# A change to a kernel

A Trainium2 kernel in raw Bass. Each change is traced through the code before it is run; then its result is given, and at the end why.

## The inputs

From the reference program:

~~~python
kernel_name = 'mk_gps_d1_gnn_r8_9fde68'
~~~

The reference program's inputs, by name, type and shape:

~~~text
x: float32 [6250, 256]
src: int32 [200000]
dst: int32 [200000]
edge_weight: float32 [200000]
L0_mix_W_qk: float32 [2, 256, 256]
L0_mix_b_qk: float32 [2, 256]
L0_mix_W_v: float32 [256, 256]
L0_mix_b_v: float32 [256]
L0_mix_gamma: float32 [256]
L0_mix_beta: float32 [256]
L0_ffn_router_w: float32 [8, 256]
L0_ffn_w1: float32 [8, 256, 256]
L0_ffn_b1: float32 [8, 256]
L0_ffn_w2: float32 [8, 256, 256]
L0_ffn_b2: float32 [8, 256]
~~~

## The kernel

This version passes the check below. Parts that the changes do not touch are left out, as marked.

~~~python
from contextlib import ExitStack
import concourse.bass as bass
from concourse import mybir
import numpy as np
F32 = mybir.dt.float32
BF16 = mybir.dt.bfloat16
I32 = mybir.dt.int32
U32 = mybir.dt.uint32
ALU = mybir.AluOpType
ACT = mybir.ActivationFunctionType
AX = mybir.AxisListType
P = 128
N = 6250
D = 256
KC = D // P
E = 200000
NEXP = 8
NXT = (2 * N + NEXP * (P - 1)) // P
EPS = 1e-5
GT = 4
GROUP = GT * P
NG = N // GROUP
TAIL = N - NG * GROUP
NT = NG * GT + 1
NB = NT
NQ = 7
GN, DN = 3, 4
CB = GN + DN
NCH = NQ * CB
REAL = (35, 35, 34, 30, 30, 30, 30)
LP, SP2 = 18, 15
HP = LP // 2
COLS = GN * 2 * LP + DN * 2 * SP2
# ... lines 34 to 45 left out
class Stage:
# ... lines 47 to 53 left out
    def sb(self, name, shape, dt=F32):
        return self.ctx.enter_context(self.nc.sbuf_tensor(f"{self.name}_{name}", shape, dt))
    def ps(self, name, shape, dt=F32):
        return self.ctx.enter_context(self.nc.psum_tensor(f"{self.name}_{name}", shape, dt))
    def sem(self, name):
        return self.ctx.enter_context(self.nc.semaphore(f"{self.name}_{name}"))
def wait_then_pass(eng, sem, value, passed):
    if isinstance(value, int):
        if value > 0:
            eng.wait_ge(sem, value)
        return
    eng.wait_ge(sem, value)
# ... lines 66 to 74 left out
class Bins:
    NV = 5
    NE = DN + GN + 1
    HALVES = 2 * CB
    HOTS = CB + sum(r % 2 for r in REAL)
# ... lines 80 to 89 stand in the diff
    KEEP_AT = BIN_AT + 4
    ROWS_AT = KEEP_AT + 4 * (GN - 1) + 1
    LAST_AT = KEEP_AT + 4 * (CB - 1)
    assert LAST_AT < NB
    LINKS = 1 + LP + 2 + 2 + 1 + CB + 1
    def __init__(self, nc, st, above, iota49, iota128, ident, low_i):
        self.nc, self.above, self.iota49, self.iota128, self.ident, self.low_i = nc, above, iota49, iota128, ident, low_i
        NV, NE = self.NV, self.NE
# ... lines 98 to 111 left out
        self.onehot = st.sb("onehot", [P, LP, CB, NB, 2], BF16)
        RH = st.sb("RH", [P, 2 * HP * NV * NB * 2], BF16)
        self.R = RH[:, :].rearrange("p (j t v b h) -> p j t v b h", j=2, t=HP, v=NV, b=NB)
# ... lines 115 to 121 stand in the diff
        self.SL = SL[:, :].rearrange("p (j t s h) -> p j t s h", j=2, t=HP, s=P)
        self.spare = SL[:, :].bitcast(F32)
# ... lines 124 to 133 stand in the diff
        self.src_i = BH[:, 0:2 * ET].bitcast(I32)
        self.dst_i = BH[:, 2 * ET:4 * ET].bitcast(I32)
# ... lines 136 to 141 stand in the diff
        self.w_left = st.sem("w_left")
        self.pe_c = st.sem("pe_c")
# ... lines 144 to 153 left out
        self.low_ready = st.sem("low_ready")
        self.weighted_done = st.sem("weighted_done")
        self.links, self.count = 0, 0
# ... lines 157 to 160 left out
        self.mm = self.base[0]
# ... lines 162 to 173 left out
    def of_pairs(a, q, k, first, to):
        at = q * COLS + (k * 2 * LP if k < GN else GN * 2 * LP + (k - GN) * 2 * SP2) + 2 * first
        return a[:, at:at + 2 * (to - first)].rearrange("p (t a h) -> p t a h", a=1, h=2)\
            .to_broadcast([P, to - first, NB, 2])
# ... lines 178 to 183 stand in the diff
            self.nc.scalar.copy(self.w1b[:, :], self.ew).then_inc(self.w_cast, 1)
        else:
            act.wait_ge(self.w_left, n)
            self.nc.scalar.copy((self.w2b, self.w3b)[n - 1][:, :], self.rest).then_inc(self.w_cast, 1)
# ... lines 188 to 195 left out
    def link(self, dve, ins):
        self.count += 1
        ins.then_inc(self.c, 1)
        dve.wait_ge(self.c, self.count)
    def dve_consts(self, dve):
# ... lines 201 to 207 stand in the diff
        self.link(dve, last)
# ... lines 209 to 229 left out
    def pe_bounds(self, pe):
# ... lines 231 to 233 left out
        nc.tensor.transpose(self.mm[0:NCH, P:2 * P], self.cmax[:, :], self.ident[:, :]).then_inc(self.pe_c, 1)
    def dve_bounds(self, dve):
        nc = self.nc
        dve.wait_ge(self.pe_c, 1)
# ... lines 238 to 244 left out
    def pe_spread(self, pe):
        pe.wait_ge(self.c, self.BOUNDED)
        self.nc.tensor.matmul(self.mm[:, 0:NCH], self.ones_f[:, :], self.diag[:, :], start=True, stop=True)\
            .then_inc(self.pe_c, 1)
    def dve_relate(self, dve):
        nc = self.nc
        assert self.count == self.BOUNDED, self.count
        dve.wait_ge(self.pe_c, 2)
        nc.vector.tensor_copy(self.low_i[:, :], self.mm[0:1, 0:NCH]).then_inc(self.low_ready, 1)
# ... lines 254 to 263 left out
    def pe_share(self, pe, q, n):
# ... lines 265 to 280 left out
        if 0 <= s < self.HALVES:
            k, part_ = divmod(s, 2)
            a, b = self.half(k, part_)
            if late == 0:
                pe.wait_ge(self.half_made, q * self.HALVES + s + 1)
                if part_ == 0:
                    if q * CB + k >= 2:
                        pe.wait_ge(self.kept, q * CB + k - 1)
# ... lines 289 to 304 left out
    def next_link(self, dve, q, ins):
        self.links += 1
        ins.then_inc(self.chain, 1)
        dve.wait_ge(self.chain, q * self.LINKS + self.links)
    def dve_share(self, dve, q, n):
        nc, onehot, before = self.nc, self.onehot, self.before
# ... lines 311 to 330 left out
        if self.CHAIN_AT <= n < self.BASE_AT:
            for t in range((n - self.CHAIN_AT) * self.LINKS_A_STEP, min((n - self.CHAIN_AT + 1) * self.LINKS_A_STEP, LP)):
                w = CB if t < SP2 else GN
                self.next_link(dve, q, nc.vector.tensor_tensor(before[:, t + 1, 0:w, :, :], before[:, t, 0:w, :, :],
# ... lines 335 to 341 stand in the diff
                                            self.base[i][:, 0:CB * NB])
            self.next_link(dve, q, ins)
            for a, b, end in ((0, GN, LP), (GN, CB, SP2)):
                ins = nc.vector.tensor_tensor(self.total[:, a:b, :], before[:, end, a:b, :, 1],
# ... lines 346 to 350 left out
        if self.SLOT_AT <= n < self.HALF_AT:
            late, part_ = divmod(n - self.SLOT_AT, 2)
            cut = SP2 // 2
            for a, b, w in ((0, cut, CB),) if part_ == 0 else ((cut, SP2, CB), (SP2, LP, GN)):
# ... lines 355 to 360 left out
                ins = nc.vector.tensor_tensor(piece, piece, other, op)
# ... lines 362 to 384 left out
        if n == self.ROWS_AT:
            dve.wait_ge(self.kept, q * CB + GN)
            if q > 0:
                dve.wait_ge(self.rows_taken, q)
            lows = self.lowb[:, q * CB:q * CB + GN].rearrange("p (a c) -> p a c", a=1)
# ... lines 390 to 403 stand in the diff
ROWS = [[P] * GT] * NG + [[TAIL]]
def norm_stage(nc, x, W_k, b_k, src_t, dst_t, ew_t, xn_dram, xnT_dram, keyT, gmax, ident, bins):
# ... lines 406 to 408 left out
    with Stage(nc, "ln") as st:
# ... lines 410 to 423 left out
        keyed = st.sem("keyed")
# ... lines 425 to 438 left out
        evacuated = st.sem("evacuated")
# ... lines 440 to 446 stand in the diff
                def load(g):
# ... lines 448 to 470 left out
            def _(pool):
                pool.dma_start(wk[:, :, :], W_k.rearrange("(c p) e -> p c e", p=P)).then_inc(w_in, 16)
                with nc.allow_non_contiguous_dma(reason="one column per feature block"):
                    pool.dma_start(bk[:, :], b_k.rearrange("(c p) -> p c", p=P)).then_inc(w_in, 16)
                bins.pool_parts(pool)
            @block.vector
            def _(dve):
# ... lines 478 to 615 left out
def mix_stage(nc, x, W_q, b_q, W_v, b_v, gamma, beta, xn_dram, xnT_dram, h, keyT, gmax, ident, bins):
    PB = 3
    U = 2 * NG + 1
    with Stage(nc, "mix") as st:
# ... lines 620 to 660 left out
        pe_c = st.sem("pe_c")
# ... lines 662 to 668 left out
        W_LOADS = 6
# ... lines 670 to 676 stand in the diff
        xnT_view = xnT_dram.rearrange("(c p) n -> p c n", p=P)
        def tiles_of(u):
            return ROWS[u // 2][2 * (u % 2):2 * (u % 2) + 2]
        with nc.Block() as block:
            @block.sync
            def _(sp):
                def load_xn(g):
# ... lines 684 to 687 left out
                    sp.dma_start(dst, node_view(xn_dram, g, ROWS[g])).then_inc(xn_in[g % 2], 16)
# ... lines 689 to 694 left out
                        sp.dma_start(dst[:, :], src.rearrange("(c p) -> p c", p=P)).then_inc(w_in, 16)
# ... lines 696 to 701 stand in the diff
                    w, r = sum(ROWS[g]), ROWS[g][0]
# ... lines 703 to 710 left out
            def _(pe):
                bins.pe_bounds(pe)
                def turn(u):
# ... lines 714 to 717 left out
                    for i, r in enumerate(tiles_of(u)):
                        at = (2 * (u % 2) + i) * P
# ... lines 720 to 827 left out
            def _(pool):
                pool.wait_ge(exped, NG + 1)
                pool.wait_ge(c, FINAL)
                for g in range(NG + 1):
                    n, r = len(ROWS[g]), ROWS[g][0]
                    pool.wait_ge(xq_done, g + 1)
                    if n == GT:
                        out, a, b = h[:, g * GT:(g + 1) * GT, :], xg[:, g % 2, :, :], \
                            qbias[:, :].rearrange("p (a d) -> p a d", a=1).to_broadcast([P, GT, D])
                    else:
                        out, a, b = h[:r, g * GT, :], xg[:r, g % 2, 0, :], qbias[:r, :]
                    nc.gpsimd.tensor_tensor(out, a, b, ALU.add).then_inc(h_done, 1)
            @block.vector
            def _(dve):
# ... lines 842 to 863 left out
                def link(ins):
                    links[0] += 1
                    ins.then_inc(c, 1)
                    dve.wait_ge(c, links[0])
# ... lines 868 to 907 left out
                dve.wait_ge(pe_c, 3)
# ... lines 909 to 926 left out
def edge_stage(nc, xn_dram, sum_dram, low_i, flag, h, ident, iota128, bins, router_w, rwT, logits, hn_dram):
    with Stage(nc, "edge") as st:
        NE, AHEAD = bins.NE, 5
        recb, recd, scale = bins.recb, bins.recd, bins.scale
        most1 = st.sb("most1", [P, 1])
        row_i = st.sb("row_i", [P, 2, NB * GN], I32)
# ... lines 933 to 946 stand in the diff
        hnb = bins.spare[:, 0:HB * D].rearrange("p (j d) -> p j d", j=HB)
        at = HB * D
        hnT = bins.spare[:, at:at + 2 * D].rearrange("p (j k r) -> p j k r", j=2, k=KC)
# ... lines 950 to 955 left out
        at += 2 * HB
        std, rstd = (bins.spare[:, at + i * HB:at + (i + 1) * HB] for i in range(2))
        at += 2 * HB
# ... lines 959 to 965 stand in the diff
        c = st.sem("c")
        hot_done = st.sem("hot_done")
        weighted_done = bins.weighted_done
        gathered = [st.sem(f"gathered{j}") for j in range(AHEAD)]
        a_done = st.sem("a_done")
        a_kept = st.sem("a_kept")
        stepped = st.sem("stepped")
        summed = st.sem("summed")
# ... lines 974 to 988 left out
        with nc.Block() as block:
            @block.sync
            def _(sp):
# ... lines 992 to 1000 stand in the diff
                    sp.dma_start(node_view(sum_dram, g, ROWS[g]), src).then_inc(h_saved[g % 4], 16)
                load_windows(1)
                for q in range(2, NQ):
                    sp.wait_ge(stepped, (q - 1) * NB)
                    load_windows(q)
                sp.wait_ge(bins.half_binned, NQ * bins.HALVES)
# ... lines 1007 to 1014 left out
            def _(pool):
                for q in range(NQ):
                    pool.wait_ge(bins.rows_ready, q + 1)
                    nc.gpsimd.tensor_copy(row_i[:, q % 2, :], bins.next_rows[:, :, :].rearrange("p b c -> p (b c)"))\
                        .then_inc(bins.rows_taken, 1)
                    pool.wait_ge(bins.rows_taken, q + 1)
                    for b in range(NB):
                        t = q * NB + b
                        if t >= AHEAD:
                            pool.wait_ge(stepped, t - AHEAD + 1)
                        for i in range(GN):
                            pool.indirect_dma_start(
                                out=G[:, t % AHEAD, i, :], out_offset=None, in_=xn_dram,
                                in_offset=bass.IndirectOffsetOnAxis(ap=row_i[:, q % 2, b * GN + i:b * GN + i + 1],
                                                                    axis=0)).then_inc(gathered[t % AHEAD], 16)
            @block.tensor
            def _(pe):
# ... lines 1032 to 1046 left out
                def route(b):
                    if b == 2:
                        pe.wait_ge(bins.decoded, NQ)
                        pe.wait_ge(rw_in, 16)
                        for k in range(KC):
                            last = nc.tensor.transpose(tp[0][:, k * NEXP:(k + 1) * NEXP], rws[:, k * P:(k + 1) * P],
                                                       ident[0:NEXP, 0:NEXP])
                        last.then_inc(rw_turned, 1)
                    if b == 5:
                        pe.wait_ge(rw_out, 1)
                    if 0 <= b - 5 < NT:
                        turn(b - 5)
                    if 0 <= b - 7 < NT:
                        score(b - 7)
                def products(q, b):
                    t = q * NB + b
                    j = t % 2
                    rb = t % AHEAD
                    pe.wait_ge(weighted_done, t + 1)
                    if t >= 2:
                        pe.wait_ge(a_kept, t - 1)
                    for i in range(DN):
                        last = nc.tensor.matmul(ap[j][:, i * P:(i + 1) * P], row_hots[:, j, i, :],
                                                weighted[:, j, GN + i, :], start=True, stop=True)
                    last.then_inc(a_done, 1)
                    if q + 1 < NQ:
# ... lines 1073 to 1086 stand in the diff
                    pe.wait_ge(win_in[q % 2], (q // 2 + 1) * 16 * DN)
                    for b in range(NB):
                        products(q, b)
                        if q + 1 == NQ and b == 0:
                            pe.wait_ge(flag_in, 1)
                            nc.tensor.transpose(mm[0:1, 0:P], most1[:, :], ident[:, :])
                            nc.tensor.transpose(mm[0:1, P:P + NCH], bins.span[:, :], ident[0:NCH, 0:NCH]).then_inc(bounds, 1)
# ... lines 1094 to 1096 left out
            def _(act):
                def keep(q, b):
                    t = q * NB + b
                    j = t % 2
                    act.wait_ge(a_done, t + 1)
                    if t >= 2:
                        act.wait_ge(stepped, t - 1)
                    nc.scalar.copy(A[:, j, :, :].rearrange("p c s -> p (c s)"), ap[j][:, :]).then_inc(a_kept, 1)
                def weigh(q, b):
                    t = q * NB + b
                    act.wait_ge(hot_done, t + 1)
                    if t >= 2:
# ... lines 1109 to 1115 stand in the diff
                    act.wait_ge(var_done, 2 * t + 2)
                    if t >= HB:
# ... lines 1118 to 1127 left out
                def route(b):
                    if b == 2:
                        act.wait_ge(rw_turned, 1)
                        nc.scalar.copy(rwT[:, :, :].rearrange("p c e -> p (c e)"), tp[0][:, 0:KC * NEXP]).then_inc(rw_out, 1)
                    if 0 <= b - 3 < NT:
                        root(b - 3)
                    if 0 <= b - 6 < NT:
                        turn_out(b - 6)
# ... lines 1136 to 1150 left out
            def _(dve):
                def one_hots(q, b):
                    t = q * NB + b
                    if t >= 2:
                        dve.wait_ge(a_done, t - 1)
                        dve.wait_ge(weighted_done, t - 1)
# ... lines 1157 to 1168 stand in the diff
                    if q == 0 and b % GT == 0:
# ... lines 1170 to 1176 stand in the diff
                    nc.vector.bn_stats(stats[0:r, t % 2, :], h[0:r, t, :]).then_inc(var_done, 1)
                    dve.wait_ge(var_done, 2 * t + 1)
                    nc.vector.bn_aggr(mv[0:r, t % HB, :], stats[0:r, t % 2, :]).then_inc(var_done, 1)
                def normalise(t):
# ... lines 1181 to 1187 left out
                    nc.vector.tensor_scalar(hnb[0:r, t % HB, :], h[0:r, t, :], mv[0:r, t % HB, 0:1],
                                            rstd[0:r, t % HB:t % HB + 1], ALU.subtract, ALU.mult).then_inc(hn_done, 1)
                    dve.wait_ge(hn_done, t + 1)
                    nc.vector.tensor_tensor(h[0:r, t, :], h[0:r, t, :], hnb[0:r, t % HB, :], ALU.add).then_inc(h_done, 1)
                def route(b):
                    if b == 0:
# ... lines 1194 to 1199 stand in the diff
                        normalise(b - 4)
                one_hots(0, 0)
                for q in range(NQ):
# ... lines 1203 to 1244 stand in the diff
        dst_i = st.sb("dst_i", [P, ET], I32)
# ... lines 1246 to 1286 left out
        passed = {e: st.sem(f"passed_{e}") for e in ("sp", "pool", "pe", "dve")}
# ... lines 1288 to 1375 left out
                        def link(ins):
                            k[0] += 1
                            ins.then_inc(c, 1)
                            wait_then_pass(dve, c, t * STEP + k[0], passed["dve"])
# ... lines 1380 to 1406 left out
                        def link(ins):
                            k[0] += 1
                            ins.then_inc(normed, 1)
                            wait_then_pass(dve, normed, t * NORM + k[0], passed["dve"])
# ... lines 1411 to 1427 left out
def ffn_stage(nc, logits, w1, b1, w2, b2, h, ident, above, iota8, iota128, hn_dram, ys_dram, b2p_dram, out):
    with Stage(nc, "ffn") as st:
# ... lines 1430 to 1433 left out
        order = st.sb("order", [P, NXT])
        number = st.sb("number", [P, NT])
# ... lines 1436 to 1447 left out
def route_block(nc, logits, share, place, expert, order, number, b1, w2, b2, b1T, w2s, b2e, b2p, wx_in, bias_in, b2p_dram,
                above, iota8, iota128,
                ident):
    NE = NT * NEXP
    with Stage(nc, "route") as st:
# ... lines 1453 to 1457 left out
        total = st.sb("total", [P, NT])
# ... lines 1459 to 1468 left out
        rank = st.sb("rank", [P, NT, NEXP])
        n_i = st.sb("n_i", [P, NEXP], I32)
        tiles = st.sb("tiles", [P, NEXP])
        tend = st.sb("tend", [P, NEXP])
        first = st.sb("first", [P, NEXP])
# ... lines 1474 to 1484 stand in the diff
        ones_f = st.sb("ones_f", [P, P])
        b2q = st.sb("b2q", [NEXP, 3, D], BF16)
# ... lines 1487 to 1492 stand in the diff
        act_c = st.sem("act_c")
        pool_c = st.sem("pool_c")
        pe_c = st.sem("pe_c")
        def over_e(a):
# ... lines 1497 to 1503 stand in the diff
            def _(act):
                act.wait_ge(c, SHIFTED)
                nc.scalar.activation(prob[:, :, :], prob[:, :, :], ACT.Exp).then_inc(act_c, 1)
                act.wait_ge(wx_in, 64)
                nc.scalar.copy(b2q[:, 0, :], b2e[:, :]).then_inc(act_c, 1)
                for k in range(2):
                    act.wait_ge(pool_c, NUMBERED + k + 1)
                    nc.scalar.copy(b2q[:, k + 1, :], b2r[:, k, :]).then_inc(act_c, 1)
            @block.sync
            def _(sp):
                sp.dma_start(b2e[:, :], b2).then_inc(wx_in, 16)
                sp.dma_start(w2s[:, :, :, :], w2.rearrange("e (c p) f -> p e c f", p=P)).then_inc(wx_in, 16)
                with nc.allow_non_contiguous_dma(reason="one column per hidden block and expert"):
                    for k in range(KC):
                        sp.dma_start(b1T[:, k, :], b1[:, k * P:(k + 1) * P].rearrange("e p -> p e")).then_inc(wx_in, 16)
                sp.wait_ge(act_c, EXPED + 3)
                sp.dma_start(b2p_dram.rearrange("k (e f) -> e k f", f=D), b2q[:, :, :]).then_inc(bias_in, 16)
                sp.wait_ge(bias_in, 16)
                sp.dma_start(b2p[:, :, :].rearrange("k e f -> k (e f)"), b2p_dram).then_inc(bias_in, 16)
            @block.gpsimd
            def _(pool):
                pool.iota(number_i[:, :], [[P, NT]], base=0, channel_multiplier=1).then_inc(pool_c, 1)
                for k in range(2):
                    pool.wait_ge(act_c, EXPED + k + 1)
                    if k:
                        pool.wait_ge(pool_c, NUMBERED + 1)
                    nc.gpsimd.tensor_tensor(b2r[:, k, :], b2r[:, 0, :] if k else b2e[:, :], b2q[:, k, :],
                                            ALU.subtract).then_inc(pool_c, 1)
                pool.wait_ge(c, COUNTED)
                pool.affine_select(out=cnt[:, :, :], in_=cnt[:, :, :], compare_op=ALU.is_ge, fill=0.0, base=N - 1,
                                   pattern=[[-P, NT], [0, NEXP]], channel_multiplier=-1).then_inc(pool_c, 1)
            @block.tensor
            def _(pe):
                pe.wait_ge(c, CAST)
# ... lines 1538 to 1543 stand in the diff
            @block.vector
            def _(dve):
                v = nc.vector
                n = [0]
                def link(ins):
                    n[0] += 1
                    ins.then_inc(c, 1)
                    dve.wait_ge(c, n[0])
# ... lines 1552 to 1582 left out
                dve.wait_ge(pe_c, 1)
# ... lines 1584 to 1590 left out
                link(v.tensor_scalar_add(n_i[:, :], cum[:, NT - 1, :], float(P - 1)))
                link(v.tensor_single_scalar(n_i[:, :], n_i[:, :], 7, op=ALU.arith_shift_right))
                link(v.tensor_copy(tiles[:, :], n_i[:, :]))
# ... lines 1594 to 1625 stand in the diff
    T2 = (NT + 1) // 2
    PIECES = [(k, a, b) for k in range(2) for a, b in ((0, T2 // 2), (T2 // 2, T2))]
    with Stage(nc, "list") as st:
        own = st.sb("own", [P, 2])
# ... lines 1630 to 1639 left out
        at = st.sb("at", [P, 2, T2, NXT, 2], BF16)
        value = st.sb("value", [P, 2, T2, 2, NXT, 2], BF16)
        rows = st.sb("rows", [P, 2, T2, P, 2], BF16)
# ... lines 1643 to 1654 stand in the diff
                                                value[:r, k, t // 2, :, :, t % 2].rearrange("p v c -> p (v c)"),
                                                start=n == 0 and t == 0, stop=n == len(PIECES) - 1 and t == NT - 1)
                last.then_inc(summed, 1)
            @block.vector
            def _(dve):
                v = nc.vector
                n = [0]
                def link(ins):
                    n[0] += 1
                    ins.then_inc(c, 1)
                    dve.wait_ge(c, n[0])
# ... lines 1666 to 1679 left out
                def over_pairs(x, a, b):
                    return x[:, :, :].rearrange("p (a c) h -> p a c h", a=1).to_broadcast([P, b - a, x.shape[1], 2])
                for k, a, b in PIECES:
# ... lines 1683 to 1689 stand in the diff
                link(v.tensor_copy(low[:, :], listed[:, NXT:2 * NXT]))
                link(v.scalar_tensor_tensor(found[:, :], listed[:, 0:NXT], float(2 * P), low[:, :], ALU.mult, ALU.add))
# ... lines 1692 to 1695 left out
def expert_block(nc, hn_dram, ys_dram, w1, b1T, w2s, b2p, wx_in, bias_in, token, target, expert, share, number, iota128, h,
                 out, ident):
    AHEAD = 7
# ... lines 1699 to 1703 left out
    with Stage(nc, "exp") as st:
# ... lines 1705 to 1727 left out
        pe_c = st.sem("pe_c")
# ... lines 1729 to 1738 left out
        passed = {e: st.sem(f"passed_{e}") for e in ("sp",)}
        both = ys_dram.rearrange("(n k) d -> n (k d)", k=2)
# ... lines 1741 to 1873 left out
                def link(ins):
                    n[0] += 1
                    ins.then_inc(c, 1)
                    dve.wait_ge(c, n[0])
# ... lines 1878 to 1915 left out
    xn_dram = nc.dram_tensor("xn_scratch", [N, D], F32).ap()
# ... lines 1917 to 1921 left out
        ident = st.sb("ident", [P, P])
# ... lines 1923 to 1926 left out
        iota128 = st.sb("iota128", [P, P])
        iota49 = st.sb("iota49", [P, NB], BF16)
        iota_i = st.sb("iota_i", [P, P], I32)
        flag = st.sb("flag", [1, 1], I32)
        low_i = st.sb("low_i", [1, NCH], I32)
# ... lines 1932 to 1967 left out
    columns, at = [], 0
# ... lines 1969 to 1971 left out
        spare = np.repeat(tiles[at + k - 1:at + k], wide - k, axis=0)
# ... lines 1973 to 1996 left out
~~~

## The check

Each version is built for the chip and then run in the instruction-level simulator with its race detector on. The run must end, and the outputs must be finite and agree with the reference within bounds. A version can fail by a data race, a semaphore race, a deadlock, NaN or inf, wrong values, a read of memory that it has not written, or a refusal by the build. The simulator fills memory that was never written with NaN and refuses most reads of bytes that still belong to an earlier tile.

## Change 1, to the kernel above

~~~diff
--- before.py
+++ after.py
@@ -80,10 +80,11 @@
     HOT_AT = 0
     HOT_STEPS = 4
     CHAIN_AT = HOT_AT + HOT_STEPS
-    LINKS_A_STEP = 5
+    LINKS_A_STEP = 4
     CHAIN_STEPS = -(-LP // LINKS_A_STEP)
     BASE_AT = CHAIN_AT + CHAIN_STEPS
-    SLOT_AT = BASE_AT + 1
+    START_AT = BASE_AT + 1
+    SLOT_AT = START_AT + 1
     SLOT_STEPS = 4
     HALF_AT = SLOT_AT + SLOT_STEPS
     BIN_AT = HALF_AT + 2
@@ -115,7 +116,7 @@
         BH = st.sb("BH", [P, (LP + 1) * CB * NB * 2], BF16)
         self.before = BH[:, :].rearrange("p (t c b h) -> p t c b h", t=LP + 1, c=CB, b=NB)
         self.start = st.sb("start", [P, CB, NB, 2], BF16)
-        self.total = st.sb("total", [P, CB, NB], BF16)
+        self.total = RH[:, 0:CB * NB].rearrange("p (c b) -> p c b", c=CB)
         self.slot = st.sb("slot", [P, LP, CB, 2], BF16)
         self.most = st.sb("most", [P, NQ])
         SL = st.sb("SL", [P, 2 * HP * P * 2], BF16)
@@ -124,10 +125,10 @@
         self.raw = st.sb("raw", [P, CB, NV, NB])
         self.ones_f = self.raw[0:NCH, 0, :, :].rearrange("p v b -> p (v b)")[:, 0:P]
         self.diag = self.raw[0:NCH, 0, :, :].rearrange("p v b -> p (v b)")[:, P:P + NCH]
-        self.recb = st.sb("recb", [P, NB, NE], BF16)
-        self.recd = st.sb("recd", [P, NB, DN])
-        self.scale = st.sb("scale", [P, NB, CB])
-        self.part = st.sb("part", [P, CB, NB])
+        self.recb = st.sb("recb", [P, 2, NB, NE], BF16)
+        self.recd = st.sb("recd", [P, 2, NB, DN], BF16)
+        self.scale = st.sb("scale", [P, 2, NB, CB])
+        self.part = self.spare[:, 0:CB * NB].rearrange("p (k b) -> p k b", k=CB)
         self.next_rows = st.sb("next_rows", [P, NB, GN], I32)
         self.iota128b = st.sb("iota128b", [P, P, 2], BF16)
         self.iota49b = st.sb("iota49b", [P, NB, 2], BF16)
@@ -136,6 +137,8 @@
         self.ew = RH[:, 0:2 * ET].bitcast(F32)
         self.rest = RH[:, 2 * ET:4 * ET].bitcast(F32)
         self.dst_f = SL[:, 0:2 * ET].bitcast(F32)
+        self.win0 = st.sb("win0", [P, DN, D])
+        self.win_in = [st.sem(f"win_in{j}") for j in range(2)]
         self.e_in = st.sem("e_in")
         self.c = st.sem("c")
         self.w_cast = st.sem("w_cast")
@@ -178,6 +181,11 @@
     def sp_load(self, sp, src_t, dst_t, ew_t):
         for d, x in ((self.src_i, src_t), (self.dst_i, dst_t), (self.ew, ew_t)):
             sp.dma_start(d, x).then_inc(self.e_in, 16)
+    def sp_windows(self, sp, xn_dram):
+        sp.wait_ge(self.low_ready, 1)
+        for i in range(DN):
+            first = sp.value_load(self.low_i[0:1, GN + i:GN + i + 1], min_val=0, max_val=N - P)
+            sp.dma_start(self.win0[:, i, :], xn_dram[bass.ds(first, P), :]).then_inc(self.win_in[0], 16)
     def act_parts(self, act, n):
         if n == 0:
             act.wait_ge(self.e_in, 48)
@@ -201,7 +209,7 @@
         nc = self.nc
         nc.vector.memset(self.ones[:, :], 1.0)
         nc.vector.memset(self.ones_f[:, :], 1.0)
-        nc.vector.memset(self.recb[:, :, self.NE - 1:self.NE], 0.0)
+        nc.vector.memset(self.recb[:, :, :, self.NE - 1:self.NE], 0.0)
         for i in range(2):
             nc.vector.tensor_copy(self.iota128b[:, :, i], self.iota128[:, :])
             last = nc.vector.tensor_copy(self.iota49b[:, :, i], self.iota49[:, :])
@@ -335,7 +343,7 @@
                                                                onehot[:, t, 0:w, :, :], ALU.add))
             if n == self.BASE_AT - 1:
                 dve.sem_inc(self.counted, 1)
-        if n == self.SLOT_AT:
+        if n == self.START_AT:
             dve.wait_ge(self.based, q + 1)
             for i in range(2):
                 ins = nc.vector.tensor_copy(self.start[:, :, :, i].rearrange("p c b -> p (c b)"),
@@ -390,14 +398,14 @@
             nc.vector.tensor_tensor(self.next_rows[:, :, :], self.raw[:, 0:GN, 1, :].rearrange("p k b -> p b k"),
                                     lows.to_broadcast([P, NB, GN]), ALU.add).then_inc(self.rows_ready, 1)
     def dve_decode(self, dve, q):
-        nc, raw = self.nc, self.raw
+        nc, raw, d = self.nc, self.raw, q % 2
         dve.wait_ge(self.kept, (q + 1) * CB)
-        if q > 0:
-            dve.wait_ge(self.weighted_done, q * NB)
+        if q > 1:
+            dve.wait_ge(self.weighted_done, (q - 1) * NB)
         self.next_link(dve, q, nc.vector.tensor_tensor(self.part[:, :, :], raw[:, :, 2, :], raw[:, :, 3, :], ALU.add))
-        nc.vector.tensor_copy(self.recb[:, :, 0:CB], raw[:, :, 0, :].rearrange("p k b -> p b k"))
-        nc.vector.tensor_copy(self.recd[:, :, :], raw[:, GN:CB, 1, :].rearrange("p k b -> p b k"))
-        nc.vector.tensor_tensor(self.scale[:, :, :], self.part[:, :, :].rearrange("p k b -> p b k"),
+        nc.vector.tensor_copy(self.recb[:, d, :, 0:CB], raw[:, :, 0, :].rearrange("p k b -> p b k"))
+        nc.vector.tensor_copy(self.recd[:, d, :, :], raw[:, GN:CB, 1, :].rearrange("p k b -> p b k"))
+        nc.vector.tensor_tensor(self.scale[:, d, :, :], self.part[:, :, :].rearrange("p k b -> p b k"),
                                 raw[:, :, 4, :].rearrange("p k b -> p b k"), ALU.add).then_inc(self.decoded, 1)
         dve.wait_ge(self.decoded, q + 1)
         assert self.links == self.LINKS, self.links
@@ -440,7 +448,7 @@
         xnT_view = xnT_dram.rearrange("(c p) n -> p c n", p=P)
         PIECES = {3: [("list", 0), ("list", 1)], 4: [("list", 2), ("list", 3)], 5: [("list", 4)], 6: [("bin", 0)],
                   7: [("bin", 1)], 8: [("bin", 2)], 9: [("bin", 3)], 10: [("bin", 4)], 11: [("bin", 5)],
-                  12: [("bin", 6), ("bin", 7)]}
+                  12: [("bin", 6), ("bin", 7), ("bin", 8)]}
         with nc.Block() as block:
             @block.sync
             def _(sp):
@@ -670,7 +678,7 @@
         SUMS, FINAL = 4, 14
         FIRST = Bins.BASE_AT
         order = list(range(FIRST, NB))
-        IN_SUMS = {u: [order.pop(0) for _ in range(2 if u in (5, 10, 15) else 1)] for u in range(U)}
+        IN_SUMS = {u: [order.pop(0) for _ in range(2 if u in (2, 5, 10, 15) else 1)] for u in range(U)}
         IN_CHAIN = [[order.pop(0) for _ in range(k)] for k in (1, 2, 1, 2)]
         IN_MIX = {g: order[g:g + 1] for g in range(NG + 1)}
         assert sorted(sum(IN_SUMS.values(), []) + sum(IN_CHAIN, []) + sum(IN_MIX.values(), [])) == list(range(FIRST, NB))
@@ -696,6 +704,7 @@
                 sp.dma_start(bv[:, :], b_v.rearrange("(a e) -> a e", a=1)).then_inc(w_in, 16)
                 for g in range(2, NG + 1):
                     load_xn(g)
+                bins.sp_windows(sp, xn_dram)
                 sp.wait_ge(p_turned, U)
                 sp.wait_ge(p_used, U)
                 for g in range(NG + 1):
@@ -933,14 +942,16 @@
         row = st.sb("row", [1, 3])
         bad = st.sb("bad", [1, 3])
         bad1 = st.sb("bad1", [1, 1])
-        win = st.sb("win", [P, 2 * DN, D])
+        win = [bins.win0, st.sb("win1", [P, DN, D])]
         hots = st.sb("hots", [P, 2, NE // 2, P, 2], BF16)
         row_hots = st.sb("row_hots", [P, 2, DN, P])
         weighted = st.sb("weighted", [P, 2, CB, P])
         A = st.sb("A", [P, 2, DN, P])
         G = st.sb("G", [P, AHEAD, GN, D])
         ap = [st.ps(f"ap{j}", [P, DN * P]) for j in range(2)]
-        op = [st.ps(f"op{j}", [P, D]) for j in range(2)]
+        OB = 4
+        op_banks = [st.ps(f"op{j}", [P, 2 * D]) for j in range(2)]
+        op = [op_banks[j % 2][:, j // 2 * D:(j // 2 + 1) * D] for j in range(OB)]
         mm = bins.mm
         LASTQ = NQ - 1
         HB = 4
@@ -959,7 +970,7 @@
         eps = bins.spare[:, at:at + 1]
         tp = bins.bp_all
         scores = bins.base[1][:, 0:NT * NEXP].rearrange("p (t e) -> p t e", e=NEXP)
-        win_in = [st.sem(f"win_in{j}") for j in range(2)]
+        win_in = bins.win_in
         h_saved = [st.sem(f"h_saved{j}") for j in range(4)]
         flag_in = st.sem("flag_in")
         bounds = st.sem("bounds")
@@ -992,9 +1003,10 @@
                 def load_windows(q):
                     for i in range(DN):
                         first = sp.value_load(low_i[0:1, q * CB + GN + i:q * CB + GN + i + 1], min_val=0, max_val=N - P)
-                        sp.dma_start(win[:, q % 2 * DN + i, :], xn_dram[bass.ds(first, P), :]).then_inc(win_in[q % 2], 16)
-                load_windows(0)
+                        sp.dma_start(win[q % 2][:, i, :], xn_dram[bass.ds(first, P), :]).then_inc(win_in[q % 2], 16)
                 for g in range(NG + 1):
+                    if g >= 3:
+                        sp.wait_ge(stepped, (g - 2) * GT)
                     if g >= 4:
                         sp.wait_ge(h_saved[g % 4], 16 * (g // 4))
                     src = h[:, g * GT:(g + 1) * GT, :] if g < NG else h[0:TAIL, g * GT, :]
@@ -1073,14 +1085,14 @@
                         bins.pe_share(pe, q + 1, b)
                     else:
                         route(b)
-                    if t >= 2:
-                        pe.wait_ge(summed, t - 1)
+                    if t >= OB:
+                        pe.wait_ge(summed, t - OB + 1)
                     pe.wait_ge(gathered[rb], (t // AHEAD + 1) * 16 * GN)
                     for i in range(GN):
-                        nc.tensor.matmul(op[j][:, :], weighted[:, j, i, :], G[:, rb, i, :], start=i == 0, stop=False)
+                        nc.tensor.matmul(op[t % OB][:, :], weighted[:, j, i, :], G[:, rb, i, :], start=i == 0, stop=False)
                     pe.wait_ge(a_kept, t + 1)
                     for i in range(DN):
-                        last = nc.tensor.matmul(op[j][:, :], A[:, j, i, :], win[:, q % 2 * DN + i, :], start=False,
+                        last = nc.tensor.matmul(op[t % OB][:, :], A[:, j, i, :], win[q % 2][:, i, :], start=False,
                                                 stop=i == DN - 1)
                     last.then_inc(stepped, 1)
                 for q in range(NQ):
@@ -1109,7 +1121,7 @@
                         act.wait_ge(stepped, t - 1)
                     for i in (*range(GN, CB), *range(GN)):
                         last = nc.scalar.activation(weighted[:, t % 2, i, :], hots[:, t % 2, i // 2, :, i % 2], ACT.Copy,
-                                                    scale=scale[:, b, i:i + 1])
+                                                    scale=scale[:, q % 2, b, i:i + 1])
                     last.then_inc(weighted_done, 1)
                 def root(t):
                     r = rows_of(t)
@@ -1157,12 +1169,12 @@
                     nc.vector.tensor_tensor(
                         hots[:, t % 2, :, :, :],
                         bins.iota128b[:, :, :].rearrange("p (a s) h -> p a s h", a=1).to_broadcast([P, NE // 2, P, 2]),
-                        recb[:, b, :].rearrange("p (t a h) -> p t a h", a=1, h=2).to_broadcast([P, NE // 2, P, 2]),
+                        recb[:, q % 2, b, :].rearrange("p (t a h) -> p t a h", a=1, h=2).to_broadcast([P, NE // 2, P, 2]),
                         ALU.is_equal)
                     nc.vector.tensor_tensor(
                         row_hots[:, t % 2, :, :],
                         iota128[:, :].rearrange("p (a s) -> p a s", a=1).to_broadcast([P, DN, P]),
-                        recd[:, b, :].rearrange("p (c a) -> p c a", a=1).to_broadcast([P, DN, P]),
+                        recd[:, q % 2, b, :].rearrange("p (c a) -> p c a", a=1).to_broadcast([P, DN, P]),
                         ALU.is_equal).then_inc(hot_done, 1)
                 def finish(q, b):
                     dve.wait_ge(stepped, q * NB + b + 1)
@@ -1170,7 +1182,23 @@
                         g = b // GT
                         dve.wait_ge(h_saved[g % 4], 16 * (g // 4 + 1))
                     r = TAIL if b == NB - 1 else P
-                    nc.vector.tensor_tensor(h[:r, b, :], h[:r, b, :], op[(q * NB + b) % 2][:r, :], ALU.add).then_inc(summed, 1)
+                    nc.vector.tensor_tensor(h[:r, b, :], h[:r, b, :], op[(q * NB + b) % OB][:r, :], ALU.add).then_inc(summed, 1)
+                def flag_chain():
+                    dve.wait_ge(bounds, 1)
+                    links = [0]
+                    def link(ins):
+                        links[0] += 1
+                        ins.then_inc(c, 1)
+                        dve.wait_ge(c, links[0])
+                    spans = mm[0:1, P:P + NCH].rearrange("p (q k) -> p q k", q=NQ)
+                    nc.vector.tensor_reduce(bad[:, 0:1], mm[0:1, 0:P], AX.X, ALU.max)
+                    nc.vector.tensor_reduce(bad[:, 1:2], spans[:, :, GN:CB], AX.XY, ALU.max)
+                    link(nc.vector.tensor_reduce(bad[:, 2:3], spans[:, :, 0:GN], AX.XY, ALU.max))
+                    nc.vector.tensor_single_scalar(row[:, 0:1], bad[:, 0:1], float(P), op=ALU.is_gt)
+                    nc.vector.tensor_single_scalar(row[:, 1:2], bad[:, 1:2], float(P), op=ALU.is_ge)
+                    link(nc.vector.tensor_single_scalar(row[:, 2:3], bad[:, 2:3], float(2 * P), op=ALU.is_ge))
+                    link(nc.vector.tensor_reduce(bad1[:, :], row[:, 0:3], AX.X, ALU.max))
+                    link(nc.vector.tensor_copy(flag[:, :], bad1[:, :]))
                 def measure(t):
                     r = rows_of(t)
                     dve.wait_ge(summed, LASTQ * NB + t + 1)
@@ -1194,6 +1222,8 @@
                         dve.wait_ge(bins.half_binned, NQ * bins.HALVES)
                         nc.vector.memset(logits[:, :, :], 0.0)
                         nc.vector.memset(eps, EPS)
+                    if b == 8:
+                        flag_chain()
                     if 0 <= b - 2 < NT:
                         measure(b - 2)
                     if 0 <= b - 4 < NT:
@@ -1203,42 +1233,29 @@
                     for b in range(NB):
                         if b + 1 < NB:
                             one_hots(q, b + 1)
+                        elif q + 1 < NQ:
+                            one_hots(q + 1, 0)
                         if b >= 2:
                             finish(q, b - 2)
+                        elif q > 0:
+                            finish(q - 1, NB - 2 + b)
                         if q + 1 < NQ:
                             bins.dve_share(dve, q + 1, b)
+                            if b == NB - 2:
+                                bins.dve_decode(dve, q + 1)
+                                if q + 2 == NQ:
+                                    nc.vector.tensor_reduce(most1[:, :], bins.most[:, :], AX.X, ALU.max).then_inc(flag_in, 1)
                         else:
                             route(b)
-                    if q + 1 < NQ:
-                        bins.dve_decode(dve, q + 1)
-                        one_hots(q + 1, 0)
-                        if q + 2 == NQ:
-                            nc.vector.tensor_reduce(most1[:, :], bins.most[:, :], AX.X, ALU.max).then_inc(flag_in, 1)
-                    finish(q, NB - 2)
-                    if q + 1 == NQ:
-                        route(NB)
-                    finish(q, NB - 1)
+                finish(LASTQ, NB - 2)
+                route(NB)
+                finish(LASTQ, NB - 1)
                 for b in range(NB + 1, NB + 4):
                     route(b)
                 dve.wait_ge(h_done, NT)
                 dve.wait_ge(scored, NT)
                 nc.vector.tensor_copy(logits[:, 0:NT - 1, :], scores[:, 0:NT - 1, :])
                 nc.vector.tensor_copy(logits[0:TAIL, NT - 1, :], scores[0:TAIL, NT - 1, :])
-                dve.wait_ge(bounds, 1)
-                links = [0]
-                def link(ins):
-                    links[0] += 1
-                    ins.then_inc(c, 1)
-                    dve.wait_ge(c, links[0])
-                spans = mm[0:1, P:P + NCH].rearrange("p (q k) -> p q k", q=NQ)
-                nc.vector.tensor_reduce(bad[:, 0:1], mm[0:1, 0:P], AX.X, ALU.max)
-                nc.vector.tensor_reduce(bad[:, 1:2], spans[:, :, GN:CB], AX.XY, ALU.max)
-                link(nc.vector.tensor_reduce(bad[:, 2:3], spans[:, :, 0:GN], AX.XY, ALU.max))
-                nc.vector.tensor_single_scalar(row[:, 0:1], bad[:, 0:1], float(P), op=ALU.is_gt)
-                nc.vector.tensor_single_scalar(row[:, 1:2], bad[:, 1:2], float(P), op=ALU.is_ge)
-                link(nc.vector.tensor_single_scalar(row[:, 2:3], bad[:, 2:3], float(2 * P), op=ALU.is_ge))
-                link(nc.vector.tensor_reduce(bad1[:, :], row[:, 0:3], AX.X, ALU.max))
-                link(nc.vector.tensor_copy(flag[:, :], bad1[:, :]))
 def any_edges_stage(nc, src_t, dst_t, ew_t, xn_dram, sum_dram, hn_dram, flag, h, rwT, logits, ident, below):
     with Stage(nc, "any") as st:
         src_i = st.sb("src_i", [P, ET], I32)
@@ -1474,11 +1491,10 @@
         pos = st.sb("pos", [P, NT])
         number_i = st.sb("number_i", [P, NT], I32)
         weight = st.sb("weight", [P, NEXP])
-        ge = st.sb("ge", [P, NEXP - 1, NXT])
-        key = st.sb("key", [P, NXT])
+        ge = st.sb("ge", [P, NEXP - 1])
+        gw = st.sb("gw", [P, NEXP - 1])
         part = st.sb("part", [P, NXT])
         own = st.sb("own", [P, 1])
-        own_i = st.sb("own_i", [P, 1], I32)
         own_e = st.sb("own_e", [P, 1])
         at = st.sb("at", [P, 1])
         put = st.sb("put", [P, 2, NXT])
@@ -1487,6 +1503,7 @@
         b2r = st.sb("b2r", [NEXP, 2, D])
         ordered = st.ps("ordered", [P, NXT])
         owned = st.ps("owned", [1, NXT])
+        keyed = st.ps("keyed", [P, NXT])
         pre = st.ps("pre", [P, NE])
         tot = st.ps("tot", [P, NE])
         c = st.sem("c")
@@ -1497,7 +1514,7 @@
             return a[:, :].rearrange("p (t a) -> p t a", a=1).to_broadcast([P, NT, NEXP])
         def over_t(a):
             return a[:, :].rearrange("p (a e) -> p a e", a=1).to_broadcast([P, NT, NEXP])
-        SHIFTED, COUNTED, CAST, PLACED = 3, 18, 19, 40
+        SHIFTED, COUNTED, CAST, KEYED, PLACED = 3, 18, 19, 35, 40
         NUMBERED, SELECTED, EXPED = 1, 4, 1
         with nc.Block() as block:
             @block.scalar
@@ -1538,6 +1555,8 @@
                 flat = cntb[:, :, :].rearrange("p t e -> p (t e)")
                 nc.tensor.matmul(pre[:, :], above[:, :], flat, start=True, stop=True)
                 nc.tensor.matmul(tot[:, :], onesb[:, :], flat, start=True, stop=True).then_inc(pe_c, 1)
+                pe.wait_ge(c, KEYED)
+                nc.tensor.matmul(keyed[:, :], ones_f[:, :], part[:, :], start=True, stop=True).then_inc(pe_c, 1)
                 pe.wait_ge(c, PLACED)
                 nc.tensor.matmul(ordered[:, :], ones_f[0:NXT, :], put[0:NXT, 0, :], start=True, stop=True)
                 nc.tensor.matmul(owned[:, :], ones_f[0:NXT, 0:1], put[0:NXT, 1, :], start=True, stop=True).then_inc(pe_c, 1)
@@ -1594,32 +1613,26 @@
                 link(v.tensor_tensor_scan(tend[:, :], ones[:, 0:NEXP], tiles[:, :], 0.0, ALU.mult, ALU.add))
                 link(v.tensor_tensor(first[:, :], tend[:, :], tiles[:, :], ALU.subtract))
                 v.tensor_scalar(weight[:, :], tiles[:, :], -float(NEXP), 1.0, ALU.mult, ALU.add)
-                link(v.tensor_tensor(ge[:, :, :],
-                                     iota128[:, 0:NXT].rearrange("p (a c) -> p a c", a=1).to_broadcast([P, NEXP - 1, NXT]),
-                                     tend[:, 0:NEXP - 1].rearrange("p (e a) -> p e a", a=1)
-                                     .to_broadcast([P, NEXP - 1, NXT]), ALU.is_ge))
-                link(v.tensor_tensor(ge[:, :, :], ge[:, :, :],
-                                     weight[:, 0:NEXP - 1].rearrange("p (e a) -> p e a", a=1)
-                                     .to_broadcast([P, NEXP - 1, NXT]), ALU.mult))
-                link(v.tensor_reduce(part[:, :], ge[:, :, :].rearrange("p e c -> p c e"), AX.X, ALU.add))
-                link(v.scalar_tensor_tensor(key[:, :], iota128[:, 0:NXT], float(NEXP), part[:, :], ALU.mult, ALU.add))
-                link(v.tensor_tensor(part[:, :], key[:, :], ident[:, 0:NXT], ALU.mult))
-                link(v.tensor_reduce(own[:, :], part[:, :], AX.X, ALU.add))
-                v.tensor_copy(own_i[:, :], own[:, :])
-                link(v.tensor_scalar(part[:, :], key[:, :], own[:, 0:1], None, ALU.is_lt))
-                v.tensor_reduce(at[:, :], part[:, :], AX.X, ALU.add)
-                link(v.tensor_single_scalar(own_i[:, :], own_i[:, :], NEXP - 1, op=ALU.bitwise_and))
-                link(v.tensor_copy(own_e[:, :], own_i[:, :]))
+                link(v.tensor_scalar(ge[:, :], tend[:, 0:NEXP - 1], number[:, 0:1], None, ALU.is_le))
+                link(v.tensor_tensor(gw[:, :], ge[:, :], weight[:, 0:NEXP - 1], ALU.mult))
+                v.tensor_reduce(own_e[:, :], ge[:, :], AX.X, ALU.add)
+                link(v.tensor_reduce(own[:, :], gw[:, :], AX.X, ALU.add))
+                link(v.scalar_tensor_tensor(own[:, :], number[:, 0:1], float(NEXP), own[:, :], ALU.mult, ALU.add))
+                link(v.tensor_scalar(part[:, :], ident[:, 0:NXT], own[:, 0:1], None, ALU.mult))
+                assert n[0] == KEYED, n
+                link(v.tensor_scalar_mul(first[:, :], first[:, :], float(P)))
+                link(v.tensor_tensor(rank[:, :, :], rank[:, :, :], over_t(first), ALU.add))
+                dve.wait_ge(pe_c, 2)
+                link(v.tensor_scalar(part[:, :], keyed[:, :], own[:, 0:1], None, ALU.is_lt))
+                link(v.tensor_reduce(at[:, :], part[:, :], AX.X, ALU.add))
                 v.tensor_scalar(put[:, 0, :], iota128[:, 0:NXT], at[:, 0:1], number[:, 0:1], ALU.is_equal, ALU.mult)
                 link(v.tensor_scalar(put[:, 1, :], iota128[:, 0:NXT], at[:, 0:1], own_e[:, 0:1], ALU.is_equal, ALU.mult))
                 assert n[0] == PLACED, n
-                link(v.tensor_scalar_mul(first[:, :], first[:, :], float(P)))
-                link(v.tensor_tensor(rank[:, :, :], rank[:, :, :], over_t(first), ALU.add))
                 for k in range(2):
                     link(v.tensor_tensor(eq[:, :, :], oh[k][:, :, :], rank[:, :, :], ALU.mult))
                     link(v.tensor_reduce(pos[:, :], eq[:, :, :], AX.X, ALU.add))
                     link(v.tensor_copy(place[:, k, :], pos[:, :]))
-                dve.wait_ge(pe_c, 2)
+                dve.wait_ge(pe_c, 3)
                 link(v.tensor_copy(order[:, :], ordered[:, :]))
                 link(v.tensor_copy(expert[:, :], owned[:, :]))
 def list_block(nc, place, token, target, order, number, iota128):
@@ -1643,12 +1656,21 @@
         listed = st.ps("listed", [P, 2 * NXT])
         c = st.sem("c")
         made = st.sem("made")
+        scaled = st.sem("scaled")
         summed = st.sem("summed")
+        AT = 4
         with nc.Block() as block:
+            @block.scalar
+            def _(act):
+                for n, (k, a, b) in enumerate(PIECES):
+                    act.wait_ge(c, AT + n + 1)
+                    nc.scalar.activation(value[:, k, a:b, 1, :, :], at[:, k, a:b, :, :], ACT.Copy, scale=own[:, k:k + 1])\
+                        .then_inc(scaled, 1)
             @block.tensor
             def _(pe):
                 for n, (k, a, b) in enumerate(PIECES):
                     pe.wait_ge(made, n + 1)
+                    pe.wait_ge(scaled, n + 1)
                     for t in range(2 * a, min(2 * b, NT)):
                         r = TAIL if t == NT - 1 else P
                         last = nc.tensor.matmul(listed[:, :], rows[:r, k, t // 2, :, t % 2],
@@ -1683,7 +1705,7 @@
                     link(v.tensor_tensor(at[:, k, a:b, :, :], over_pairs(line, a, b), of_pairs(in_tile[:, k, :], a, b, NXT),
                                          ALU.is_equal))
                     v.tensor_tensor(value[:, k, a:b, 0, :, :], at[:, k, a:b, :, :], of_pairs(tile_b, a, b, NXT), ALU.mult)
-                    v.tensor_scalar(value[:, k, a:b, 1, :, :], at[:, k, a:b, :, :], own[:, k:k + 1], None, ALU.mult)
+                    assert n[0] == AT + PIECES.index((k, a, b)) + 1, n
                     v.tensor_tensor(rows[:, k, a:b, :, :], over_pairs(slot, a, b), of_pairs(in_row[:, k, :], a, b, P),
                                     ALU.is_equal).then_inc(made, 1)
                 dve.wait_ge(summed, 1)
~~~

### Trace

1. Hunks in order.
- `Bins` constants: `LINKS_A_STEP` 4, new `START_AT`; all later step numbers shift.
- `total` aliases `RH`, `part` aliases `spare`; `recb`, `recd` (now BF16), `scale` gain a slot `q % 2`; `win0`, `win_in` move into `Bins`.
- `sp_windows` loads the q=0 windows in the mix stage.
- The `start` copy moves to `START_AT`; `dve_decode` waits on a smaller `weighted_done`.
- `PIECES`, `IN_SUMS` rescheduled.
- Edge stage: `win` as a list; `op` becomes 4 views in 2 PSUM banks; SP waits on `stepped`; PE waits `summed >= t - OB + 1`; `flag_chain` moves into `route(8)`; DVE loop reordered.
- Route block: new PSUM `keyed`, `KEYED = 35`, `pe_c` counts to 3.
- List block: one product moves to ScalarE, semaphore `scaled`.

2. Step constants. `CHAIN_STEPS = -(-18 // 4) = 5`, so `BASE_AT` 9, `START_AT` 10, `SLOT_AT` 11, `HALF_AT` 15, `BIN_AT` 17, `KEEP_AT` 21, `ROWS_AT` 30, `LAST_AT = 21 + 24 = 45 < 49`. `PIECES` now holds bins 0..8, matching `FIRST = 9`. `order` has 40 entries; `U = 25` with four doubles pops 29, `IN_CHAIN` pops 6, and 5 stay for `IN_MIX`: 40 in all. The assert holds.

3. PSUM shape. `[P, 2 * D]` fp32 is 2048 bytes a partition, exactly one bank; the old `[P, D]` tensors were 1024 bytes each. The views: `op[0]` = bank 0, columns 0:256; `op[1]` = bank 1, 0:256; `op[2]` = bank 0, 256:512; `op[3]` = bank 1, 256:512. So steps t and t-2 always share a bank. How the other PSUM tensors add up is in lines left out.

4. Written-bits. `start=i == 0` of step t clears the bits of the whole bank. The group of t-2 in that bank has ended in PE program order, and only bits are cleared, so its data stay readable. Each group begins with its own start, so no partial sum is overwritten.

5. Is a PE write into a bank kept apart from the DVE read of the other half? PE in `products` waits `pe.wait_ge(summed, t - OB + 1)` for `t >= 4`, that is for `finish` of step t-4. DVE in `finish` waits `dve.wait_ge(stepped, q * NB + b + 1)` and then reads `op[... % OB]`.
- t=2: PE writes `op[2]`, bank 0, with no wait on `summed`. Its other waits are `weighted_done >= 3`, `a_kept >= 1`, `gathered`, `a_kept >= 3`. All but `gathered` trace back to `hot_done`, at most `hot_done >= 3`, raised by `one_hots(0, 2)` at DVE trip b=1; Pool's gathers for t=2 wait only for `rows_ready` and `rows_taken`. DVE runs `finish(0, 0)`, reading `op[0]` in bank 0, at trip b=2, after `one_hots(0, 3)`, needing only `stepped >= 1` and `h_saved`. Neither side waits for the other.
- t=10: PE needs `summed >= 7` and writes `op[2]`; `finish(0, 8)` reads `op[0]` at trip b=10 and raises `summed` to 9. Same bank, unordered.
- t=342: slot 2; the read of step 340, slot 0, is the matching one.
Could `bins.pe_share` order them? It waits on `half_made` and `kept` only at some steps in the printed part, and the remainder is left out; for q=6 it is replaced by `route(b)`, whose printed waits fall at b=2 and b=5, with `turn` and `score` left out. No printed line ties PE step t to `finish` of t-2; the old `pe.wait_ge(summed, t - 1)` did that and is removed. The Trainium skill, "PSUM — Partial Sum Buffer", states that two engines on one bank and quadrant collide even at disjoint columns, and that guarding must be by bank, not by address. Both accesses span all 128 partitions. This is a bank conflict, first at t=2.

6. Deadlock from the new SP wait? Store g needs `stepped >= (g - 2) * 4`. `finish(0, 4g)` needs store g. For g=3: SP needs `stepped >= 4`, steps 0..3, which need no `summed`; `finish(0, 12)` comes far later. For g=12: `stepped >= 40`. `finish(0, 48)` now runs at q=1, b=1. `load_windows(1)` follows store 12 and PE needs it at t=49, after step 39. No cycle forms.

7. `win_in`. `sp_windows` adds 4 × 16 = 64 to `win_in[0]`; PE waits `(q // 2 + 1) * 16 * DN` = 64 at q=0 and 128 at q=2. `load_windows(2)` follows `stepped >= 49`, so the first 64 cannot be filled by later DMAs. `low_i` is written by `dve_relate`, which raises `low_ready`; `sp_windows` waits for it. Index `GN + i` equals the old index at q=0.

8. Decode slots. Decode of q+1 runs at b=47 into slot `(q+1) % 2`, after `LAST_AT` 45. It waits `weighted_done >= q * NB`, all ScalarE reads of `scale` from round q-1, the last user of that slot. DVE reads of `recb` for round q-1 came before increments of `hot_done` that those activations waited for. `one_hots(q + 1, 0)` at b=48 follows `dve.wait_ge(self.decoded, q + 1)`. `recd` holds row offsets meant to be below 128, exact in BF16. The memset covers both slots.

9. Aliases. `part` takes 343 floats at the start of `SL`, which PE reads as a matmul operand; the decode first waits `kept >= (q + 1) * CB`, which follows the last binning of that round if `kept` is raised after it, and that line is left out. `total` in `RH[:, 0:343]` is written at step 10, before the halves are made from step 15; its readers and the makers of `R` are left out.

10. `flag_chain` at `route(8)` waits `bounds >= 1`, raised by PE after q=6, b=0, which needs `flag_in`, raised at q=5, b=47. It reads `mm = base[0]`, while PE's `route` uses `tp` and `base[1]`. `c` counts 1..4 as before.

11. Route block. Old links from `ge` to `PLACED`: 10; new: 5 up to `KEYED`, then 2, 2, 1, also 10, so the count before is 30, `KEYED` 35, `PLACED` 40. `weight` is written unlinked and read after one link. `keyed` is `[128, 105]` fp32, 420 bytes; `NXT = 13516 // 128 = 105`. PE reads `part` after `c >= 35`; DVE rewrites it after `pe_c >= 2`. `keyed[p, c]` sums `ident[k, c] * own[k] = own[c]`, the old `key`; `own_e` counts ended experts. One PSUM input per instruction is kept.

12. List block. ScalarE waits `c >= AT + n + 1`, raised by the link that writes `at` piece n; PE waits `scaled`. ScalarE writes `value[..., 1]`, DVE `value[..., 0]`, disjoint bytes. `AT = 4` is checked by the assert; the earlier links are left out.

13. Weighing. Steps 2, 6, 7, 8, 11, 12 close on quoted lines; steps 9 and 10 rest partly on unseen lines. Step 5 leaves TensorE writes and VectorE reads of one PSUM bank unordered on nearly every step of the edge stage from t=2. The bytes themselves stay ordered by `summed >= t - 3`, so values would survive if only addresses were compared. The forecast is a PSUM bank conflict reported as a data race.

Verdict before the run: it fails with a data race (chance of passing: 22 in 100).

### Result

The version failed with a data race.

~~~text
PsumBankConflict: PSUM bank conflict (core 0): PE WRITE(edge_op0) and the earlier DVE READ(edge_op0) both use PSUM bank 6, partitions 0-31, and nothing orders them: the earlier instruction is DVE instruction #431 and engine PE is only synchronized with DVE instructions through #426.
Prior Instruction I-18065 : DVE TensorTensor wait:S[edge_h_saved0]>=16 out=[dt.float32@all_xn_set:[[12544, 128], [1, 256]]] in=[dt.float32@all_xn_set:[[12544, 128], [1, 256]], dt.float32@edge_op0_set:[[512, 128], [1, 256]]] op=AluOpType.add  update:S[edge_summed]++1
Current Instruction I-6231 :  PE Matmult wait:S[edge_gathered2]>=48 out=[dt.float32@edge_op0_set+256:[[512, 128], [1, 256]]] in=[dt.float32@edge_G_set+1536:[[3840, 128], [1, 256]], dt.float32@edge_weighted_set:[[1792, 128], [1, 128]]] start_tensor_calc=True stop_tensor_calc=False tile_size=(128, 128) tile_position=(0, 0) 
~~~

## Trying a fix

Step 5 found this fault. The matmul with `wait:S[edge_gathered2]>=48` writes `edge_op0_set+256`, step 2's view, while VectorE instruction #431 reads step 0's half of bank 6; TensorE is synchronized only through #426. The repair makes TensorE's `summed` wait count banks, not views.

~~~diff
--- before.py
+++ after.py
@@ -1086,6 +1086,6 @@
                     else:
                         route(b)
-                    if t >= OB:
-                        pe.wait_ge(summed, t - OB + 1)
+                    if t >= len(op_banks):
+                        pe.wait_ge(summed, t - len(op_banks) + 1)
                     pe.wait_ge(gathered[rb], (t // AHEAD + 1) * 16 * GN)
                     for i in range(GN):
~~~

Step t now waits for the sum of step t-2, the last read in its bank; older reads precede it, so every bank conflict between `op` writes and sums closes. The sum comes in trip t after `one_hots` of t+1, which needs only `a_done` of t-1, so no cycle forms; decode at 47 follows sum 45. The chief risk is a hidden fault in the later rounds, such as the aliases in `RH` and `spare`, whose users are partly left out. Chance of passing: 77 in 100.

The patched version passed the check.

The patch cures the fault: with two banks, step t waits for the sum of step t-2. The other hunks stay, but `op` gains no depth from four views, as the wait equals the removed `summed, t - 1`. The forecast's "needs only `a_done` of t-1" is false: `dve.wait_ge(weighted_done, t - 1)` stands beside it, also for step t-1, and no cycle follows. The hunks passed only together, and the patched version was not run on a chip.

## Why change 1 failed

The Trainium skill, "PSUM — Partial Sum Buffer", gives the rule: two engines must not touch one bank and quadrant unordered, even at disjoint columns. Before the change each bank held one accumulator, and the wait for the sum of step t-2 covered its last reader. A chip would be harmed whenever the accesses overlap: error status, and mostly wrong read data.

The trace in hindsight. The forecast of the trace was right, and step 5 decided it, with step 3 giving the bank layout. Step 5 left open what the unseen lines of `pe_share` do; the message settles that they give no order at t=2. Its cases t=10 and t=342 were not reached by the failing run. Step 13 is wrong to count step 12 among those that close on quoted lines, since the links that make `AT = 4` are left out. Steps 9 and 12 and the PSUM total in step 3 rested on left-out lines: the build accepted the space and the asserts, and the aliases `total` and `part` stand unchanged in the patched version, which passed the simulator.

To carry over. When PSUM accumulators become column slices of a shared bank and the ring depth in the producer's wait grows, map each slot to its bank and check that the producer's wait covers the last access by any other engine to that bank in the same 32-partition quadrants, not only to the same columns.
